# Masked eight-head attention with a shared projection, gathered over kept tokens

A Trainium2 kernel in Tile, and a series of changes to it. Each change is traced through the code, then its result is given.

`early` counts and ranks the kept tokens of all 8 batches, and `late` gathers their rows of `x` by indirect DMA, transposes them on the Tensor engine and projects them with one weight matrix that serves as query, key and value. The main loop walks 32 pairs `(b, pr)` of a batch and two heads, and inside each pair five key chunks: score matmuls, an `AF.Exp` activation with row sums, and value matmuls into two `av` banks. `plan` places the loading, searching, gathering and output work of neighbouring batches as ranked tasks in these `(b, pr, c)` slots. Tile derives the waits from the tile accesses in code order, while `note`, `open_slot` and `pass_gate` add the one kind of wait it is asked for by hand, between matmuls of different row tiles into one bank. A flag computed at the end selects a fallback over all tokens.

## The inputs

The reference program's inputs, by name, type and shape:

~~~text
x: float32 [8, 512, 1024]
cond_2048: float32 [8, 1024]
L0_cond_Wq: float32 [512, 512]
L0_cond_Wo: float32 [512, 512]
~~~

## The kernel

This version passes the check below. Parts that the changes do not touch are left out, as marked.

~~~python
import math
from collections import defaultdict, deque
from contextlib import ExitStack
import concourse.bass as bass
import concourse.tile as tile
from concourse import mybir
from concourse.masks import make_identity
from concourse._compat import with_exitstack
F32 = mybir.dt.float32
I32 = mybir.dt.int32
AF = mybir.ActivationFunctionType
ALU = mybir.AluOpType
AX = mybir.AxisListType
PSUM = bass.MemoryType.PSUM
DRAM = bass.MemoryType.DRAM
NH = 8
NEG = -1e30
BIG = 3.0e38
Q = 32
SHORT = 536
LONG = 576
TINY = 1e-26
@with_exitstack
def attention_of_all_tokens(ctx, tc, x, mask, out, ident, wqT, woT):
    nc = tc.nc
    B, D, T = x.shape
    P = 128
    DK = D // NH
    SCALE = 1.0 / math.sqrt(DK)
    ND = D // P
    NT = T // P
    NB = 512
    NN = T // NB
    G = NB // P
    A = P // Q
    sb = ctx.enter_context(tc.tile_pool(name="gsb", bufs=2))
    ps = ctx.enter_context(tc.tile_pool(name="gps", bufs=2, space=PSUM))
    dr = ctx.enter_context(tc.tile_pool(name="gdr", bufs=2, space=DRAM))
    def bank(name):
        return ps.tile([P, NB], F32, tag="t", name=name, bufs=4)
    xs, cqs, ncs, npens = {}, {}, {}, {}
    def load_batch(b):
        xs[b] = []
        for c in range(ND):
            xt = sb.tile([P, T], F32, tag="x", name=f"x_{b}_{c}", bufs=ND)
            nc.sync.dma_start(xt, x[b, c * P : (c + 1) * P, :])
            xs[b].append(xt)
    def load_mask(b):
        cq = sb.tile([P, NT], F32, tag="cq", name=f"cq_{b}")
        with nc.allow_non_contiguous_dma(reason="a column of the mask"):
            nc.sync.dma_start(cq, mask[b].rearrange("(t p) -> p t", p=P))
        n = sb.tile([P, NB], F32, tag="nc", name=f"nc_{b}")
# ... lines 53 to 58 left out
        npen = sb.tile([P, T], F32, tag="npen", name=f"npen_{b}")
# ... lines 60 to 63 left out
    def prep_tasks(b, pr):
        nm = f"{b}_{pr}"
        qT = sb.tile([P, T], F32, tag="qT", name=f"qT_{nm}", bufs=1)
        def project(n):
            cols = slice(n * NB, (n + 1) * NB)
            pq = bank(f"pq_{nm}_{n}")
            for dc in range(ND):
                nc.tensor.matmul(
                    pq,
                    wqT[:, dc, pr * P : (pr + 1) * P],
                    xs[b][dc][:, cols],
                    start=(dc == 0),
                    stop=(dc == ND - 1),
                )
            nc.scalar.copy(qT[:, cols], pq)
            if n < NN - 1:
                return
            for h in range(2):
                rows = slice(h * DK, (h + 1) * DK)
                q2 = sb.tile([P, T], F32, tag="q2", name=f"q2_{nm}_{h}", bufs=3)
                nc.sync.dma_start(q2[0:DK, :], qT[rows, :])
                nc.sync.dma_start(q2[DK:P, 0:NB], qT[rows, NB:T])
                nc.sync.dma_start(q2[DK:P, NB:T], qT[rows, 0:NB])
                k2 = sb.tile([P, NB], F32, tag="k2", name=f"k2_{nm}_{h}", bufs=3)
                nc.gpsimd.tensor_tensor(k2, q2[:, 0:NB], ncs[b], ALU.mult)
                q2s[b, pr, h], k2s[b, pr, h] = q2, k2
        def values():
            v = sb.tile([P, T], F32, tag="v", name=f"v_{nm}", bufs=1)
# ... lines 92 to 94 left out
            vds[b, pr] = dr.tile([P, T], F32, tag="vd", name=f"vd_{nm}", bufs=3)
# ... lines 96 to 98 left out
    def spread(b, pr, h):
        if (b, pr) not in vds:
            return
        v4 = sb.tile([P, DK, T // Q], F32, tag="v4", name=f"v4_{b}_{pr}_{h}", bufs=2)
        for a in range(A):
            nc.sync.dma_start(
                v4[a * Q : (a + 1) * Q, :, :].rearrange("i (d j) b -> i d (j b)", d=2),
                vds[b, pr][h * DK : (h + 1) * DK, :].rearrange("(d i) n -> i d n", i=Q),
            )
        v4s[b, pr, h] = v4
    es, rs, sums, ris, tes, rbs, cTs, avs = {}, {}, {}, {}, {}, {}, {}, {}
    def scores(u):
        b, pr, h, c = u
        nm = "%d_%d_%d_%d" % u
        q2, k2 = q2s[b, pr, h], k2s[b, pr, h]
        s = ps.tile([P, T], F32, tag="s", name=f"s_{nm}")
        for r in range(2):
            at = (c * P + r * NB) % T
            nc.tensor.matmul(
                s[:, r * NB : (r + 1) * NB],
                q2[r * DK : (r + 1) * DK, at : at + P],
                k2[r * DK : (r + 1) * DK, :],
                start=True,
                stop=True,
            )
        if c == 0:
            sums[b, pr, h] = sb.tile([P, NT], F32, tag="sum", name=f"sum_{nm}")
            rs[b, pr, h] = sb.tile([P, T // Q, NT, Q], F32, tag="r", name=f"r_{nm}")
        e = sb.tile([P, T], F32, tag="e", name=f"e_{nm}", bufs=3)
        least = sb.tile([P, 1], F32, tag="least", name=f"least_{nm}", bufs=4)
        nc.vector.tensor_tensor_reduce(
            e, s, npens[b], cqs[b][:, c : c + 1], BIG, ALU.add, ALU.min, least
        )
        nc.scalar.activation(
            e, e, AF.Exp, bias=least, scale=-1.0, accum_out=sums[b, pr, h][:, c : c + 1]
        )
        es[u] = e
    def turn(u):
        b, pr, h, c = u
        nc.vector.transpose(
            rs[b, pr, h][:, :, c, :], es.pop(u).rearrange("p (b j) -> p b j", j=Q)
        )
    def invert(head):
        ris[head] = sb.tile([P, NT], F32, tag="ri", name="ri_%d_%d_%d" % head)
        nc.vector.reciprocal(ris[head], sums.pop(head))
    def shares(head):
# ... lines 145 to 149 left out
        rt = sb.tile([NT, P], F32, tag="rt", name=f"rt_{nm}")
        nc.scalar.copy(rt, pt[:NT, :P])
        row = dr.tile([NT, P], F32, tag="row", name=f"row_{nm}")
        nc.sync.dma_start(row, rt)
        if h == 0:
            rbs[b, pr] = sb.tile([P, T], F32, tag="rb", name=f"rb_{nm}", bufs=1)
# ... lines 156 to 159 left out
    def attend(head, part):
# ... lines 161 to 180 left out
        if h == 0:
            tes[b, pr] = [
                sb.tile([P, NT, A, Q], F32, tag=f"te{m}", name=f"te{m}_{nm}", bufs=1)
                for m in range(2)
            ]
            cTs[b, pr] = [
                sb.tile([P, NB], F32, tag="cT", name=f"cT_{nm}_{n}", bufs=10) for n in range(NN)
# ... lines 188 to 207 left out
    def output(b, ec, n):
        nm = f"{b}_{ec}_{n}"
        cols = slice(n * NB, (n + 1) * NB)
        xr = sb.tile([P, NB], F32, tag="xr", name=f"xr_{nm}")
# ... lines 212 to 221 left out
        o = sb.tile([P, NB], F32, tag="o", name=f"o_{nm}")
# ... lines 223 to 270 left out
def attention_of_kept_tokens(ctx, tc, x, mask, wq, wo, out, ident, wqT, woT, verdict, flag):
    nc = tc.nc
    B, D, T = x.shape
    P = 128
    DK = D // NH
    SCALE = 1.0 / math.sqrt(DK)
    ND = D // P
    NT = T // P
    NB = 512
    NN = T // NB
    G = NB // P
    A = P // Q
    NQ = 4
    NC = -(-LONG // P)
    LAST = NC - 1
    LP = LAST * P
    W = NC * P
    assert LP < SHORT < LONG == LP + DK and DK == P // 2
    NK = KH = END = 0
    sizes, places = [], []
    heads = [slice(h * DK, (h + 1) * DK) for h in range(2)]
    def fit_to(n):
        nonlocal NK, KH, END
        NK, KH, END = n, n // 2, n - LP
        assert max(Q, END) in (Q, DK)
        sizes[:] = [P] * LAST + [END]
        places[:] = [slice(END + c * P, END + (c + 1) * P) for c in range(LAST)] + [slice(0, END)]
    sb = ctx.enter_context(tc.tile_pool(name="fsb", bufs=2))
    ps = ctx.enter_context(tc.tile_pool(name="fps", bufs=2, space=PSUM))
    dr = ctx.enter_context(tc.tile_pool(name="fdr", bufs=2, space=DRAM))
    keep = ctx.enter_context(tc.tile_pool(name="keep", bufs=1))
    quadrant = keep.tile([P, A], F32, name="quadrant")
    within = keep.tile([P, Q], F32, name="within")
    key = keep.tile([P, NC], F32, name="key")
    kept = keep.tile([P, B], F32, name="kept")
    origin = keep.tile([P, B, NT], I32, name="origin")
    placed = keep.tile([P, B, NT], F32, name="placed")
    block_origin = keep.tile([P, NT], I32, name="block_origin")
    pads = keep.tile([P, B, NC], F32, name="pads")
    pens = keep.tile([P, B, NC], F32, name="pens")
    blanks = keep.tile([P, B, NC], F32, name="blanks")
    low = keep.tile([P, 2, LAST], F32, name="low")
    lowest = keep.tile([P, DK], F32, name="lowest")
    sums = [keep.tile([P, 2, NC], F32, name=f"sums_{i}") for i in range(2)]
    ris = [keep.tile([P, Q], F32, name=f"ris_{i}") for i in range(2)]
    homes = [keep.tile([B * NT, P], F32, name=f"home_{i}") for i in range(2)]
    seen = {}
    ranks = dr.tile([B * NT, P], F32, name="ranks", bufs=1)
    rows_of_x = [dr.tile([T + 1, D], F32, name=f"xd_{b}", bufs=1) for b in range(B)]
    def bank(name, tag="t"):
        return ps.tile([P, NB], F32, tag=tag, name=name, bufs=2)
# ... lines 322 to 324 left out
    def load_piece(b, r, d, queue=None):
        if r == 0 and d == 0:
            xs[b] = []
        if d == 0:
            xs[b].append(sb.tile([P, ND, NB], F32, tag="x", name=f"x_{b}_{r}", bufs=NN))
        rows = x[b, d * P : (d + 1) * P, r * NB : (r + 1) * NB]
        (queue or nc.sync).dma_start(xs[b][r][:, d, :], rows)
    def turn_first(i):
        n = T // NQ
        if i == 0:
            seen["xt"] = sb.tile([P, D // Q, T // A], F32, tag="whole", name="xt_0", bufs=1)
# ... lines 336 to 346 left out
    def turn(b, i):
        n = T // NQ
        r, at = divmod(i * n, NB)
        xt = sb.tile([P, n // Q, P], F32, tag="xt", name=f"xt_{b}_{i}", bufs=2)
# ... lines 351 to 363 left out
    def end_rows(b, queue=None):
        (queue or nc.gpsimd).dma_start(
            rows_of_x[b][T, :].rearrange("(a f) -> a f", a=Q), seen["zero"]
        )
    def add_features(b, i):
        r, d = divmod(i, ND)
        if i == 0:
            xbars[b] = (sb if b else keep).tile([P, ND, NN], F32, tag=f"xbar_{min(b, 1)}", name=f"xbar_{b}")
        junk = sb.tile([P, NB], F32, tag="junka", name=f"junka_{b}_{i}", bufs=1)
        nc.scalar.activation(junk, xs[b][r][:, d, :], AF.Copy, accum_out=xbars[b][:, d, r : r + 1])
    def mean_of(b):
        total = sb.tile([P, ND], F32, tag="total", name=f"total_{b}")
        nc.vector.tensor_tensor(total, xbars[b][:, :, 0], xbars[b][:, :, 1], ALU.add)
        xmeans[b] = sb.tile([P, ND, A], F32, tag="mean", name=f"mean_{b}")
        nc.vector.tensor_tensor(
            xmeans[b],
            total.unsqueeze(2).to_broadcast([P, ND, A]),
            quadrant.unsqueeze(1).to_broadcast([P, ND, A]),
            ALU.mult,
        )
    def place_ranks(b):
        rank = sb.tile([P, T], F32, tag="rank", name=f"rank_{b}", bufs=1)
        found = sb.tile([P, NC], F32, tag="found", name=f"found_{b}")
        if b:
            source = sb.tile([P, NC], I32, tag="source", name=f"source_{b}")
        else:
            source = keep.tile([P, NC], I32, name="source_0")
# ... lines 391 to 397 left out
    def search(b, i):
        rank, found, source = searches[b]
        junk = sb.tile([P, T], F32, tag="junk", name=f"junk_{b}_{i}", bufs=1)
        col = slice(i, i + 1)
        n = T - i * P
        nc.vector.tensor_scalar(
            junk[:, :n], rank[:, i * P :], key[:, col], 0.0, ALU.is_le, ALU.add, accum_out=found[:, col]
        )
        nc.vector.tensor_scalar(source[:, col], found[:, col], float(i * P), None, ALU.add)
    def wait_for_values(pair):
        tick = sb.tile([1, 2], F32, tag="tick", name="tick_%d_%d" % pair)
        nc.gpsimd.tensor_copy(tick, vs[pair][0:1, 0, DK - 1 : DK + 1])
    def gather(b, i):
        n = sizes[i]
        if i == 0:
            xins[b] = {}
        xin = sb.tile([P, D], F32, tag="xin", name=f"xin_{b}_{i}", bufs=NC)
        nc.gpsimd.indirect_dma_start(
            out=xin[:n, :],
            out_offset=None,
            in_=rows_of_x[b],
            in_offset=bass.IndirectOffsetOnAxis(ap=searches[b][2][:n, i : i + 1], axis=0),
        )
        xins[b][i] = xin
    def collect(b, i, tag="t", copy=None):
        n = sizes[i]
        xin = xins[b][i]
        pt = bank(f"xc_{b}_{i}", tag)
        for d in range(ND):
            nc.tensor.transpose(
                pt[:, d * n : (d + 1) * n], xin[:n, d * P : (d + 1) * P], ident[:n, :n]
            )
        (copy or nc.vector.tensor_copy)(
            xcs[b][:, :, i * P : i * P + n],
            pt[:, : ND * n].rearrange("p (d n) -> p d n", d=ND),
        )
    def put_mean(b):
        xcs[b] = sb.tile([P, ND, NK + 1], F32, tag="xc", name=f"xc_{b}", bufs=2)
        pm = bank(f"mean_{b}")
        for d in range(ND):
            nc.tensor.matmul(
# ... lines 439 to 443 left out
    def place_queries(pair, tag="t"):
# ... lines 445 to 447 left out
        qTs[pair] = sb.tile([P, n], F32, tag="qT", name=f"qT_{b}_{pr}", bufs=2)
        pqs[pair] = [bank(f"pq_{b}_{pr}_{hf}", tag) for hf in range(2)]
    def project_first(pair):
# ... lines 451 to 462 left out
        take_queries(pair)
    def project(pair, cross, tag="t"):
        b, pr = pair
        if not cross:
            place_queries(pair, tag)
        for d in range(ND):
            for r in range(2):
                rows = slice(r * DK, (r + 1) * DK)
                hf = r ^ cross
                n = KH + hf
                for h in range(2):
                    at = pr * P + h * DK
                    mm = nc.tensor.matmul(
                        pqs[pair][hf][heads[h], :n],
                        wqT[rows, d, at : at + DK],
                        xcs[b][rows, d, hf * KH : hf * KH + n],
                        start=(not cross and d == 0),
                        stop=(cross == 1 and d == ND - 1),
                    )
                    if cross:
                        pass_gate(mm)
        if cross:
            take_queries(pair)
    def take_queries(pair):
# ... lines 487 to 496 left out
        qms[pair] = sb.tile([P, 1], F32, tag="qm", name=f"qm_{b}_{pr}", bufs=4)
        nc.vector.tensor_copy(qms[pair], hi[:, KH : KH + 1])
    def turn_values(pair):
        nm = "%d_%d" % pair
        qT = qTs[pair]
        v = vs[pair] = sb.tile([P, NC, P], F32, tag="v", name=f"v_{nm}", bufs=2)
# ... lines 503 to 521 left out
    def square(pair):
        sq = sb.tile([P, NC, P], F32, tag="sq", name="sq_%d_%d" % pair, bufs=1)
        nc.scalar.activation(sq, vs[pair], AF.Square)
        return sq
    def top_of(pair, sq):
        nm = "%d_%d" % pair
        lengths = sb.tile([P, 2 * NC], F32, tag="len", name=f"len_{nm}")
# ... lines 529 to 534 left out
        tops[pair] = sb.tile([P, 1], F32, tag="top", name=f"top_{nm}")
        nc.vector.tensor_reduce(tops[pair], lengths, axis=AX.X, op=ALU.max)
    def bias_of(pair):
# ... lines 538 to 551 left out
        m = sb.tile([P, 3], F32, tag="m", name=f"m_{nm}")
# ... lines 553 to 556 left out
        biases[pair] = sb.tile([P, NC], F32, tag="bias", name=f"bias_{nm}")
        nc.vector.tensor_scalar(biases[pair], pens[:, b, :], m, None, ALU.add)
    def blank_share(pair):
        b, pr = pair
        nm = f"{b}_{pr}"
        share = sb.tile([P, NC], F32, tag="share", name=f"share_{nm}")
# ... lines 563 to 570 left out
    def note(read):
        reader[0] = reader[0] or read.ins.name
    def open_slot():
        gate[0] = reader[0] or reader[1]
        reader[0] = None
    def pass_gate(mm):
        if gate[0]:
            tc.add_manual_dep(mm.ins, gate[0], behind, reason="other row tiles' banks")
            gate[0] = None
    def scores(pair, c):
        qT, nm = qTs[pair], "%d_%d_%d" % (*pair, c)
        acc = sums[pair[1] % 2]
        if c < LAST:
            e = sb.tile([P, 2, 2, KH], F32, tag="e", name=f"e_{nm}", bufs=4)
            s = [ps.tile([P, 2, NB], F32, tag="s", name=f"s_{nm}_{h}") for h in range(2)]
            for hf in range(2):
                for h in range(2):
                    for r in range(2):
                        to = slice(r * DK, (r + 1) * DK)
                        at = c * P + r * DK
                        nc.tensor.matmul(
                            s[h][to, hf, :KH],
                            qT[heads[h], at : at + DK],
                            qT[heads[h], hf * KH : (hf + 1) * KH],
                            start=True,
                            stop=True,
                        )
            of = [t[:, :, :KH] for t in s]
        else:
            e = sb.tile([P, 2, KH], F32, tag="el", name=f"el_{nm}")
            s = ps.tile([P, 2, NB], F32, tag="s", name=f"s_{nm}")
            for h in range(2):
                for hf in range(2):
                    to = slice(hf * DK, (hf + 1) * DK)
                    nc.tensor.matmul(
                        s[to, h, :KH],
                        qT[heads[h], LP : LP + DK],
                        qT[heads[h], hf * KH : (hf + 1) * KH],
                        start=True,
                        stop=True,
                    )
            of = [s[:, h, :KH] for h in range(2)]
        for h in range(2):
            act = nc.scalar.activation(
                e[:, h],
                of[h],
                AF.Exp,
                bias=biases[pair][:, c : c + 1],
                scale=SCALE,
                accum_out=acc[:, h, c : c + 1],
            )
            if h == 0:
                reader[1] = act.ins.name
        es[pair, c] = e
    def weigh(pair, c, cross):
        v, e = vs[pair], es[pair, c]
        first = (pair, c) not in begun
        begun.add((pair, c))
        if c == 0 and first:
            avs[pair] = [bank("av_%d_%d_%d" % (*pair, hf), "av") for hf in range(2)]
        for r in range(2):
            rows = slice(r * DK, (r + 1) * DK)
            hf = r ^ cross
            for h in range(2):
                mm = nc.tensor.matmul(
                    avs[pair][hf][heads[h], :KH],
                    v[rows, c, heads[h]],
                    e[rows, h, hf, :] if c < LAST else e[rows, h, :],
                    start=(c == 0 and first),
                    stop=(c == LAST),
                )
                pass_gate(mm)
    def weigh_behind(pair, before, c):
        cross = c in (2, 4)
        if c == 0:
            if before:
                weigh(before, LAST - 1, cross)
                weigh(before, LAST, cross)
            return
        if c > 1:
            weigh(pair, c - 2, cross)
        weigh(pair, c - 1, cross)
    def place_contexts(pair):
        b, pr = pair
        half = (b, pr // 2)
        if pr % 2 == 0:
            n = LP + max(Q, END)
            halves[half] = sb.tile([P, 2, n], F32, tag="cT", name="cT_%d_%d" % half, bufs=ND)
# ... lines 659 to 665 left out
    def end_values_last(pair):
        cT = place_contexts(pair)
        for hf, av in enumerate(avs.pop(pair)):
            if hf:
                sum_last(pair)
            cols = slice(hf * KH, (hf + 1) * KH)
            nc.vector.tensor_tensor(cT[:, cols], av[:, :KH], rbs[pair][:, cols], ALU.mult)
        mean_last(pair)
    def mean_last(pair):
        cT = cTs[pair]
        n = cT.shape[1] - NK + 1
        nc.vector.tensor_copy(cT[:, NK - 1 :], qms.pop(pair).to_broadcast([P, n]))
    def spread(pair, inv):
        rb = rbs[pair] = sb.tile([P, W], F32, tag="rb", name="rb_%d_%d" % pair)
        for at, n in ((0, LAST), (LAST, 1)):
            pt = bank("rb_%d_%d" % (pair[1], at))
            for i in range(n):
                for h in range(2):
                    nc.tensor.matmul(
                        pt[h * DK : (h + 1) * DK, i * P : (i + 1) * P],
                        inv[:, h, at + i : at + i + 1].to_broadcast([P, DK]),
                        ident,
                        start=True,
                        stop=True,
                    )
            note(nc.scalar.copy(rb[:, at * P : (at + n) * P], pt[:, : n * P]))
    def inverses(pair):
        b, pr = pair
        acc, ri = sums[pr % 2], ris[pr % 2]
        nc.vector.tensor_tensor(
            acc, acc, shares.pop(pair).unsqueeze(1).to_broadcast([P, 2, NC]), ALU.add
        )
        nc.vector.tensor_tensor(low, low, acc[:, :, :LAST], ALU.min)
        nc.vector.tensor_scalar(acc[:, :, :LAST], acc[:, :, :LAST], TINY, None, ALU.max)
        inv = ri[:, : 2 * NC].rearrange("p (h c) -> p h c", h=2)
        nc.vector.reciprocal(inv[:, :, :LAST], acc[:, :, :LAST])
        nc.vector.tensor_copy(inv[:, :, LAST], acc[:, :, LAST])
        return inv
    def invert(pair):
        b, pr = pair
        inverses(pair)
        ri = ris[pr % 2]
        rt = sb.tile([P, Q], F32, tag="rt", name=f"rt_{b}_{pr}")
        nc.vector.transpose(rt, ri)
        row = dr.tile([2, NC, A, Q], F32, tag="row", name=f"row_{b}_{pr}")
        for a in range(A):
            nc.gpsimd.dma_start(
                row[:, :, a, :].rearrange("h c j -> (h c) j"), rt[a * Q : a * Q + 2 * NC, :]
            )
        inverted[pair] = row
    def load_inverses(pair):
        b, pr = pair
        row = inverted.pop(pair)
        rb = sb.tile([P, W], F32, tag="rb", name=f"rb_{b}_{pr}")
# ... lines 720 to 738 left out
    def place_outputs(b):
        if b not in ods:
            ods[b] = dr.tile([NK, D], F32, tag="od", name=f"od_{b}")
        return ods[b]
    def output(b, i, k=0, of=1):
# ... lines 744 to 746 left out
        if k == 0:
            pos[b, i] = sb.tile([P, D], F32, tag="oc", name=f"oc_{b}_{i}", bufs=ND)
# ... lines 749 to 764 left out
        for j in range(parts):
            nc.gpsimd.dma_start(od[places[i], j * w : (j + 1) * w], oc[j * n : j * n + sizes[i], :w])
    def mix_weights(k):
        m = 2 * P
        at = lambda i, j: woT[:, 2 * i : 2 * i + 2, j * m : (j + 1) * m]
# ... lines 770 to 772 left out
    def quarter(b, i, j):
        return halves[b, j][:, :, i * 2 * P : (i + 1) * 2 * P]
    def mix_contexts(b, k):
        if k == 3:
            mixes[b, 3] = mixes[b, 1]
        else:
            mixes[b, k] = sb.tile([P, 2, 2 * P], F32, tag="mix", name=f"mix_{b}_{k}")
# ... lines 780 to 787 left out
    def half_product(b, k):
# ... lines 789 to 811 left out
        if k == 1:
            sides[b, 1] = sb.tile([P, D], F32, tag="oc", name=f"side_{b}_1", bufs=ND)
# ... lines 814 to 817 left out
        if k in (5, 6):
            sides[b, k] = sb.tile([P, D], F32, tag="oc", name=f"side_{b}_{k}", bufs=ND)
# ... lines 820 to 822 left out
        if (b, row) not in joined:
            joined[b, row] = sb.tile([P, 2, D], F32, tag="joined", name=f"joined_{b}_{row}")
        to = joined[b, row]
        def join(col, other):
            cols = slice(col * m, (col + 1) * m)
            note(nc.vector.tensor_tensor(to[:, :, cols], po, side(other), ALU.add))
# ... lines 829 to 834 left out
        elif row:
            nc.vector.tensor_tensor(side(6), po, side(6), ALU.add)
        whole = k == 3 or row and (b, 8) in sides
        sides[b, 8] = sides.get((b, 8)) or bool(row) or None
        if sides[b, 8] is None:
            del sides[b, 8]
        if whole:
            od = place_outputs(b)
            first = places[2 * row].start
            nc.gpsimd.dma_start(
                od[first : first + m, :].rearrange("(t p) e -> p t e", p=P), to
            )
    partials = {}
    def plain(pr):
        return woT[:, pr, :].rearrange("p (a d f) -> p d a f", a=A, d=ND)
    def last_products(b, i, prs, po):
        n = max(Q, sizes[i])
        for pr in prs:
            first, last = pr == prs[0], pr == prs[-1]
            if i < LAST:
                to = po.rearrange("p (d a f) -> p d a f", a=A, d=ND)
                nc.tensor.matmul(
                    to, cTs[b, pr][:, i * P : i * P + n], plain(pr), start=first, stop=last
                )
                continue
            w = D * n // P
            for j in range(P // n):
                nc.tensor.matmul(
                    po[j * n : (j + 1) * n, :w].rearrange("p (d a f) -> p d a f", a=A, f=Q),
                    cTs[b, pr][:, i * P : i * P + n],
                    plain(pr)[:, j * (w // P) : (j + 1) * (w // P)],
                    start=first,
                    stop=last,
                )
    def width(i):
        return D * max(Q, sizes[i]) // P
    def begin_output(b, i):
        po = bank(f"pa_{b}_{i}")
        last_products(b, i, range(ND - 1), po)
        pa = sb.tile([P, D], F32, tag="xin", name=f"pa_{b}_{i}", bufs=NC)
        note(nc.scalar.copy(pa[:, : width(i)], po[:, : width(i)]))
        partials[i] = pa
    def end_output(b, i, tag):
        n, w = max(Q, sizes[i]), width(i)
        od = place_outputs(b)
        po = bank(f"po_{b}_{i}", tag)
        last_products(b, i, [ND - 1], po)
        tag = "oc" if i < LAST else "short"
        oc = sb.tile([P, w], F32, tag=tag, name=f"oc_{b}_{i}", bufs=ND if i < LAST else 1)
        nc.vector.tensor_tensor(oc[:, :w], po[:, :w], partials[i][:, :w], ALU.add)
        if i < LAST:
            nc.sync.dma_start(od[places[i], :], oc)
            return
        for j in range(P // n):
            (nc.scalar, nc.sync)[j % 2].dma_start(
                od[places[i], j * w : (j + 1) * w], oc[j * n : j * n + sizes[i], :w]
            )
    def place_blocks():
# ... lines 893 to 898 left out
    def in_blocks(t):
        return t.rearrange("(k f) (a n) -> a f k n", f=Q, a=A)
    def load_rows(b, i):
        g = sb.tile([P, D], F32, tag="g", name=f"g_{b}_{i}", bufs=NT)
# ... lines 903 to 909 left out
    def finish_blocks(b, i):
        if i == 0:
            wholes[b] = sb.tile([P, D // Q, T // A], F32, tag="whole", name=f"whole_{b}", bufs=1)
# ... lines 913 to 920 left out
            def store(a):
                nc.sync.dma_start(
                    in_blocks(out[b])[a][:, :, cols], whole[a * Q : (a + 1) * Q, :, cols]
                )
            stores[0].extend(lambda a=a: store(a) for a in range(A))
    def fetch_last(b):
        for i in range(NT):
            tag, bufs = ("xin", NC) if i < NC else ("g", NT)
            g = sb.tile([P, D], F32, tag=tag, name=f"g_{b}_{i}", bufs=bufs)
            rows = min(NK, END + (i + 1) * P)
            nc.gpsimd.indirect_dma_start(
                out=g,
                out_offset=None,
                in_=ods[b][0:rows, :],
                in_offset=bass.IndirectOffsetOnAxis(ap=origin[:, b, i : i + 1], axis=0),
            )
            gs[b, i] = g
    def fetch(b, i):
        nc.gpsimd.indirect_dma_start(
            out=gs[b, i],
# ... lines 941 to 958 left out
    def issue_stores(n=1):
        for store in stores[1]:
            store()
        stores[1] = stores[0][:n]
        stores[0] = stores[0][n:]
    pairs = [(b, pr) for b in range(B) for pr in range(ND)]
    def load_weights(w, nm, queue=None):
        ws = []
        for e in range(ND):
            t = sb.tile([P, D], F32, tag="g", name=f"{nm}_{e}", bufs=NT)
# ... lines 969 to 971 left out
    def load_outputs():
        t = weights["mix"] = weights.get("mix") or keep.tile([P, ND, D], F32, name="wo")
        for e in range(ND):
            nc.sync.dma_start(t[:, e, :], wo[e * P : (e + 1) * P, :])
        return [t[:, e, :] for e in range(ND)]
# ... lines 977 to 999 left out
    def early():
        BC = B * NT
        mrow = keep.tile([BC, P], F32, name="mrow")
# ... lines 1003 to 1007 left out
        seen["zero"] = keep.tile([Q, D // Q], F32, name="zero")
# ... lines 1009 to 1011 left out
        ones = keep.tile([P, P], F32, name="ones")
        nc.gpsimd.memset(ones, 1.0)
        upto = keep.tile([P, P], F32, name="upto")
        before = keep.tile([BC, B, NT], F32, name="before")
        same = keep.tile([BC, B], F32, name="same")
        def where(t, src, pattern, op, base, mult):
            nc.gpsimd.affine_select(
                t, src, pattern=pattern, compare_op=op, fill=0.0, base=base, channel_multiplier=mult
            )
# ... lines 1021 to 1036 left out
        totals = keep.tile([BC, 2], F32, name="totals")
        spread = keep.tile([BC, 2, P], F32, name="spread")
        odd = keep.tile([BC, P], F32, name="odd")
# ... lines 1040 to 1046 left out
        mcol = keep.tile([P, BC], F32, name="mcol")
# ... lines 1048 to 1056 left out
        rank = keep.tile([BC, P], F32, name="rank_row")
        nc.scalar.copy(rank, pr[:BC, :P])
        nc.vector.tensor_copy(kept, pk[:, 0:B])
        most = keep.tile([P, 2], F32, name="most")
# ... lines 1061 to 1094 left out
    def load_mixed():
        BC = B * NT
# ... lines 1097 to 1099 left out
        mixed = seen["mixed"] = keep.tile([BC, P], F32, tag="mixed", name="mixed")
# ... lines 1101 to 1104 left out
    def turn_mixed():
        BC = B * NT
# ... lines 1107 to 1112 left out
    def rank_mixed():
        BC = B * NT
# ... lines 1115 to 1123 left out
        rank = seen["rank"] = keep.tile([BC, P], F32, tag="mixed_rank", name="mixed_rank")
# ... lines 1125 to 1139 left out
    def place_all():
        BC = B * NT
# ... lines 1142 to 1148 left out
    def turn_places():
        BC = B * NT
# ... lines 1151 to 1154 left out
    def plan():
        todo = defaultdict(list)
        held = {}
        def put(b, pr, c, task, *args, rank=0):
            todo[b, pr, c].append((rank, task, args))
        def squares(pair):
            held[pair] = square(pair)
        def bias_and_share(pair):
            bias_of(pair)
            blank_share(pair)
# ... lines 1165 to 1172 left out
        for n in range(1, B):
# ... lines 1174 to 1180 left out
            else:
                b = n - 2
                if n == 2:
                    loads = [(0, 1, i) for i in range(NC)] + [(0, 2, i) for i in range(3)]
                    turns = [(0, 2, 3), (0, 2, 4), (0, 3, 1), (0, 3, 3)]
                    feats = [(0, 2, 3)] * 2 + [(0, 2, 4)] * 2
                    feats += [(0, 3, 0), (0, 3, 1), (0, 3, 2), (0, 3, 4)]
                else:
                    loads = [(b, 0, i) for i in range(4)]
                    loads += [(b, 1, 0), (b, 1, 2), (b, 1, 4), (b, 2, 0)]
                    turns = [(b, 1, 1), (b, 2, 1), (b, 2, 3), (b, 3, 1)]
                    feats = [(b, 1, 1), (b, 1, 4), (b, 2, 1), (b, 2, 4), (b, 2, 4)]
                    feats += [(b, 3, 1), (b, 3, 4), (b, 3, 4)]
# ... lines 1194 to 1196 left out
                finds = [(b + 1, 0, c) for c in (0, 1, 3, 4, 2)]
                takes = [(b + 1, 0, 0), (b + 1, 0, 1), (b + 1, 0, 3), (b + 1, 1, 0), (b + 1, 0, 3)]
                for pr in range(ND - 1):
                    put(b + 1, pr, 3, wait_for_values, (b + 1, pr + 1), rank=1)
                means, mean = (b + 1, 0, 1), (b + 1, 0, 3)
                turned = [(b + 1, 1, 3)] * 2 + [(b + 1, 2, 3)] * 2 + [(b + 1, 1, 3)]
            for i in range(NQ):
                put(*turns[i], turn, n, i, rank=6.8 if turns[i][2] == LAST - 1 else 1)
# ... lines 1205 to 1207 left out
            for i in range(NC):
                put(*finds[i], search, n, i, rank=4.6 if n > 1 and finds[i][2] == LAST else 0)
                put(*takes[i], gather, n, i, rank=2)
                if i in (0, 2):
                    put(*turned[i], collect, n, i, rank=7)
                else:
                    put(*turned[i], collect, n, i, "t", nc.scalar.copy, rank=7.2)
            put(*means, mean_of, n)
            put(*mean, put_mean, n, rank=6.5)
        for b in range(B - 1):
            nxt = b + 1
            steps = ((1, 2), (6, 5), (7, 4, LAST + P), (3,))
            at = [(nxt, 1), (nxt, 2), (nxt, 3), (nxt + 1, 0)]
            if b == B - 3:
                steps = ((1, 2), (6, 5, LAST + P), (7, 3, 4))
            elif b == B - 2:
                steps = ((1, 2, 6, 5, 4, 7, 3, LAST + P),)
            for i, step in enumerate(steps):
                for k in step:
                    task, k = (output, k - P) if k > P else (half_product, k)
                    put(*at[i], 3, task, b, k, rank=7.1)
                    if b == B - 2 and task is half_product and k == 5:
                        for j in (2, 3):
                            put(*at[i], 3, mix_contexts, b, j, rank=7.1)
            if b < B - 2:
                put(nxt, 1, 3, mix_contexts, b, 0, rank=6.8)
                put(nxt, 1, 3, mix_contexts, b, 1, rank=6.8)
                put(nxt, 3, 2, mix_contexts, b, 2, rank=5.5)
                put(nxt, 3, 2, mix_contexts, b, 3, rank=5.5)
            else:
                for k in range(2):
                    put(nxt, 1, 1 + k, mix_contexts, b, k, rank=5.5)
            if b < B - 3:
                after = [(nxt + 1, i // NC, i % NC) for i in range(4 * NC)]
                firsts = after[3:]
                slots = [(1, 3)] * 3 + [(2, 0)] + [(2, 3)] * 3 + [(3, 0)]
                slots = [(nxt + 1, *at) for at in slots]
                ends = [(2, 0), (2, 3), (2, 3), (2, 4), (3, 0), (3, 3), (3, 3), (3, 3)]
                ends = [(nxt + 1, *at) for at in ends]
            elif b == B - 3:
                firsts = [(nxt, 2 + i // NC, i % NC) for i in range(2, 2 + NT)]
                slots = [(nxt + 1, 0, i // 2) for i in range(NT)]
                ends = [(1, 0), (1, 0)] + [(1, 3)] * (NT - 2)
                ends = [(nxt + 1, *at) for at in ends]
            else:
                firsts = [(nxt, 1 + i // NC, i % NC) for i in range(NT)]
                slots = [(2, 1), (2, 1), (2, 2), (2, 3), (2, 4), (3, 0), (3, 0), (3, 1)]
                slots = [(nxt, *at) for at in slots]
                ends = [(nxt, 3, c) for c in (0, 0, 3, 3, 3, 3, 3, 3)]
            for i in range(NT):
                put(*firsts[i], load_rows, b, i, rank=1)
                put(*slots[i], fetch, b, i, rank=3)
            for i, at in enumerate(ends):
                put(*at, finish_blocks, b, i, rank=(2, 2, 2, 6.8, 4.5)[at[2]])
        last = B - 1
        for i in (LAST, 0, 1, 2):
            put(last, 3, 3 + (i == 2), begin_output, last, i, rank=7)
        for k in range(ND):
            put(*((0, 3, 1), (0, 3, 2), (0, 3, 3), (1, 1, 2))[k], mix_weights, k, rank=5.5)
# ... lines 1267 to 1273 left out
        put(0, 2, 2, place_blocks, rank=0)
        return todo
    def late(n):
        fit_to(n)
        ods.clear()
        begun.clear()
        sides.clear()
        joined.clear()
        reader[:] = None, None
        mean_of(0)
        for i in range(NC):
            gather(0, i)
        count_blanks()
        end_rows(1)
        for r in range(NN):
            for d in range(ND):
                load_piece(1, r, d, nc.gpsimd)
        load_mixed()
        put_mean(0)
        if n != SHORT:
            load_outputs()
        turn_outputs(0, "av")
        for i in range(NC):
            if i < ND - 1:
# ... lines 1298 to 1304 left out
        for i in range(ND, ND + 2):
            add_features(1, i)
        project(pairs[1], 0, "av")
        open_slot()
        top_of(pairs[0], sq)
        bias_of(pairs[0])
        blank_share(pairs[0])
        todo = plan()
        settled = defaultdict(list)
        for p in range(len(pairs) - 2):
            settled[p + 1, LAST].append(pairs[p])
        inv = None
        for p, pair in enumerate(pairs):
            b, pr = pair
            before = pairs[p - 1] if p else None
            final = p + 1 == len(pairs)
            for c in range(NC):
                scores(pair, c)
                open_slot()
                if c == 0 and not final:
                    project(pairs[p + 1], int(p == 0))
                weigh_behind(pair, before, c)
                if c == 0 and before:
                    end_values(before)
                    if final:
                        inv = inverses(before)
                    else:
                        invert(before)
                tasks = sorted(todo[b, pr, c], key=lambda t: t[0])
                for rank, task, args in tasks:
                    if rank < 5:
                        task(*args)
                if final and c == 1:
                    spread(before, inv)
                    contexts(before)
                for rank, task, args in tasks:
                    if rank >= 5:
                        task(*args)
                for earlier in settled[p, c]:
                    contexts(earlier)
                issue_stores(1 + (p >= len(pairs) - ND - 1))
                if before in inverted and c == 2:
                    load_inverses(before)
        while stores[0] or stores[1]:
            issue_stores()
        last = pairs[-1]
        open_slot()
        weigh_behind(None, last, 0)
        spread(last, inverses(last))
        begin_output(B - 1, LAST - 1)
        end_values_last(last)
        for j, i in enumerate((LAST, 0, 1, 2, 3)):
            end_output(B - 1, i, ("t", "av")[j % 2])
        worst = sb.tile([P, 2], F32, tag="worst", name="worst")
        nc.vector.tensor_reduce(
            worst[:, 0:1], low.rearrange("p h c -> p (h c)"), axis=AX.X, op=ALU.min
        )
        nc.vector.tensor_reduce(worst[:, 1:2], lowest, axis=AX.X, op=ALU.min)
        nc.vector.tensor_tensor(worst[:, 0:1], worst[:, 0:1], worst[:, 1:2], ALU.min)
        pt = bank("worst_t")
        nc.tensor.transpose(pt[:1, :P], worst[:, 0:1], ident)
        one = sb.tile([1, 1], F32, tag="one", name="one")
        nc.vector.tensor_reduce(one, pt[:1, :P], axis=AX.X, op=ALU.min)
        nc.vector.tensor_scalar(one, one, TINY, None, ALU.is_lt)
        nc.vector.tensor_copy(flag, one)
        fetch_last(B - 1)
        for i in range(NT):
            finish_tokens(B - 1, i)
    return early, late
@with_exitstack
def turn_all_weights(ctx, tc, weights, ident):
    nc = tc.nc
    P, ND, D = weights[0][1].shape
    sb = ctx.enter_context(tc.tile_pool(name="wsb", bufs=2 * ND))
    ps = ctx.enter_context(tc.tile_pool(name="wps", bufs=2, space=PSUM))
    for k, (w, wT) in enumerate(weights):
        rows = []
        for e in range(ND):
            t = sb.tile([P, D], F32, tag="w", name=f"w_{k}_{e}")
            nc.sync.dma_start(t, w[e * P : (e + 1) * P, :])
            rows.append(t)
        for d in range(ND):
            pt = ps.tile([P, D], F32, tag="wt", name=f"wt_{k}_{d}")
            for e in range(ND):
                nc.tensor.transpose(
                    pt[:, e * P : (e + 1) * P], rows[e][:, d * P : (d + 1) * P], ident
                )
            nc.scalar.copy(wT[:, d, :], pt)
@with_exitstack
def kernel_body(
# ... lines 1395 to 1397 left out
    mask: bass.AP,
    wq: bass.AP,
    wo: bass.AP,
    out: bass.AP,
):
    nc = tc.nc
    B, D, T = x.shape
    P = 128
    ND = D // P
    const = ctx.enter_context(tc.tile_pool(name="const", bufs=1))
    ident = const.tile([P, P], F32, name="ident")
    wqT = const.tile([P, ND, D], F32, name="wqT")
    woT = const.tile([P, ND, D], F32, name="woT")
    verdict = const.tile([P, 1], I32, name="verdict")
    flag = const.tile([1, 1], I32, name="flag")
    with ExitStack() as pools:
        early, late = attention_of_kept_tokens(
            pools, tc, x, mask, wq, wo, out, ident, wqT, woT, verdict, flag
        )
        with tc.manual_schedule():
            early()
        fit = nc.values_load(verdict[0:1, 0:1], min_val=0, max_val=2 * T)
        with tc.If(fit < SHORT) as short:
            with tc.manual_schedule():
                late(SHORT)
        with short.Else():
            with tc.If(fit < LONG):
                with tc.manual_schedule():
                    late(LONG)
    again = nc.values_load(flag[0:1, 0:1], min_val=0, max_val=1)
    with tc.If(again > 0):
        turn_all_weights(tc, [(wq, wqT), (wo, woT)], ident)
        attention_of_all_tokens(tc, x, mask, out, ident, wqT, woT)
_INS = ['x', 'cond_2048', 'L0_cond_Wq', 'L0_cond_Wo']
_OUTS = [((8, 512, 1024), 'float32')]
def kernel(**inputs):
    import numpy as _np
    import concourse.bacc as _bacc
    import concourse.tile as _tile
    from concourse import mybir as _mybir
    from concourse.bass_utils import run_bass_kernel_spmd as _run
    nc = _bacc.Bacc("TRN2", target_bir_lowering=False, num_devices=1)
    arrays, args = {}, []
    for name in _INS:
        a = _np.ascontiguousarray(inputs[name])
        arrays[f"in_{name}_dram"] = a
        args.append(nc.dram_tensor(f"in_{name}_dram", a.shape, _mybir.dt.from_np(a.dtype), kind="ExternalInput").ap())
    for i, (shape, dtype) in enumerate(_OUTS):
        dt = _mybir.dt.from_np(_np.dtype(dtype))
        args.append(nc.dram_tensor(f"out_{i}_dram", shape, dt, kind="ExternalOutput").ap())
    with _tile.TileContext(nc) as tc:
        kernel_body(tc, *args)
    r = _run(nc, [arrays], core_ids=[0])
    got = tuple(r.results[0][f"out_{i}_dram"] for i in range(len(_OUTS)))
    return got[0]
~~~

## The check

Each version is built for the chip and then run in the instruction-level simulator with its race detector on. The run must end, and the outputs must be finite and agree with the reference within bounds. A version can fail by a data race (a PSUM bank conflict among them), a semaphore race, a deadlock, NaN or inf, wrong values, a read of memory that it has not written, or a refusal by the build. The simulator fills memory that was never written with NaN and refuses most reads of bytes that still belong to an earlier tile. Tile gives a tile its slot at its first write; tiles of one tag take their slots in the order in which the code first writes them, while other ready work may be reordered; a deadlock over slots is found when the kernel is built.

## Change 1, to the kernel above

~~~diff
--- before.py
+++ after.py
@@ -410,7 +410,7 @@
     def gather(b, i):
         n = sizes[i]
         if i == 0:
-            xins[b] = {}
+            xins[b] = []
         xin = sb.tile([P, D], F32, tag="xin", name=f"xin_{b}_{i}", bufs=NC)
         nc.gpsimd.indirect_dma_start(
             out=xin[:n, :],
@@ -418,7 +418,7 @@
             in_=rows_of_x[b],
             in_offset=bass.IndirectOffsetOnAxis(ap=searches[b][2][:n, i : i + 1], axis=0),
         )
-        xins[b][i] = xin
+        xins[b].append(xin)
     def collect(b, i, tag="t", copy=None):
         n = sizes[i]
         xin = xins[b][i]
~~~

The change turns `xins[b]` from a dict keyed by `i` into a list that `gather` appends to and `collect` still indexes with `i`. Two things are to be checked: whether `gather` runs in increasing `i` for every batch, so that `xins[b][i]` is the tile of gather `i`, and whether `collect` transposes only the `sizes[i]` rows that were written in its `xin`.

For every `n` above 1, `takes = [(b + 1, 0, 0), (b + 1, 0, 1), (b + 1, 0, 3), (b + 1, 1, 0), (b + 1, 0, 3)]` places the gathers, with `b + 1` equal to `n - 1`. Gathers 2 and 4 share slot `(n - 1, 0, 3)`; gather 3 stands in `(n - 1, 1, 0)`, one pair later. `late` walks `pairs` in order with `c` inside, so the appends come in the order 0, 1, 2, 4, 3. `xins[n][3]` is the tile of gather 4, and `xins[n][4]` is that of gather 3.

In `late(SHORT)` `sizes` is four times 128 and then 24. `collect(n, 4)` comes before `collect(n, 3)`, at `(n - 1, 1, 3)`. All five tiles are appended by then, so no index fails, and 24 rows of chunk 3 go into the columns of chunk 4. `collect(n, 3)`, at `(n - 1, 2, 3)`, transposes 128 rows of a tile in which gather 4 wrote 24.

The other 104 tokens of chunk 3 reach `xcs[n]` nowhere, so batches 2 to 7 project and attend over the wrong tokens.

Verdict: it gives wrong values.

Result: the version gave wrong values.

~~~text
output 0 (8, 512, 1024): relative error 3.004e-01 (under 2e-2 is asked for); farthest at (6, 231, 507): 3.7003543376922607 for -1.8900749683380127
~~~

## Change 2, to the kernel above

This one passes the check and is taken as given; a later change starts from it.

~~~diff
--- before.py
+++ after.py
@@ -410,7 +410,7 @@
     def gather(b, i):
         n = sizes[i]
         if i == 0:
-            xins[b] = {}
+            xins[b] = []
         xin = sb.tile([P, D], F32, tag="xin", name=f"xin_{b}_{i}", bufs=NC)
         nc.gpsimd.indirect_dma_start(
             out=xin[:n, :],
@@ -418,7 +418,7 @@
             in_=rows_of_x[b],
             in_offset=bass.IndirectOffsetOnAxis(ap=searches[b][2][:n, i : i + 1], axis=0),
         )
-        xins[b][i] = xin
+        xins[b].append(xin)
     def collect(b, i, tag="t", copy=None):
         n = sizes[i]
         xin = xins[b][i]
@@ -1194,10 +1194,9 @@
                 for i in range(NN * A):
                     put(*loads[i], load_piece, n, i // A, i % A)
                 put(b, 2, 0, load_ranks, n)
-                finds = [(b + 1, 0, c) for c in (0, 1, 3, 4, 2)]
-                takes = [(b + 1, 0, 0), (b + 1, 0, 1), (b + 1, 0, 3), (b + 1, 1, 0), (b + 1, 0, 3)]
-                for pr in range(ND - 1):
-                    put(b + 1, pr, 3, wait_for_values, (b + 1, pr + 1), rank=1)
+                finds = [(b + 1, 0, min(i, 3)) for i in range(NC)]
+                takes = [(b + 1, 0, 0)] + [(b + 1, 0, 3)] * (NC - 1)
+                put(b + 1, 0, 3, wait_for_values, (b + 1, 1), rank=1)
                 means, mean = (b + 1, 0, 1), (b + 1, 0, 3)
                 turned = [(b + 1, 1, 3)] * 2 + [(b + 1, 2, 3)] * 2 + [(b + 1, 1, 3)]
             for i in range(NQ):
@@ -1206,7 +1205,7 @@
                 if feats[i]:
                     put(*feats[i], add_features, n, i, rank=1)
             for i in range(NC):
-                put(*finds[i], search, n, i, rank=4.6 if n > 1 and finds[i][2] == LAST else 0)
+                put(*finds[i], search, n, i)
                 put(*takes[i], gather, n, i, rank=2)
                 if i in (0, 2):
                     put(*turned[i], collect, n, i, rank=7)
@@ -1221,7 +1220,7 @@
             if b == B - 3:
                 steps = ((1, 2), (6, 5, LAST + P), (7, 3, 4))
             elif b == B - 2:
-                steps = ((1, 2, 6, 5, 4, 7, 3, LAST + P),)
+                steps = ((1, LAST + P, 2, 6, 5, 7, 3, 4),)
             for i, step in enumerate(steps):
                 for k in step:
                     task, k = (output, k - P) if k > P else (half_product, k)
@@ -1239,9 +1238,7 @@
                     put(nxt, 1, 1 + k, mix_contexts, b, k, rank=5.5)
             if b < B - 3:
                 after = [(nxt + 1, i // NC, i % NC) for i in range(4 * NC)]
-                firsts = after[3:]
-                slots = [(1, 3)] * 3 + [(2, 0)] + [(2, 3)] * 3 + [(3, 0)]
-                slots = [(nxt + 1, *at) for at in slots]
+                firsts, slots = after[3:], after[6:]
                 ends = [(2, 0), (2, 3), (2, 3), (2, 4), (3, 0), (3, 3), (3, 3), (3, 3)]
                 ends = [(nxt + 1, *at) for at in ends]
             elif b == B - 3:
~~~

## Change 3, on top of change 2

~~~diff
--- before.py
+++ after.py
@@ -1220,7 +1220,7 @@
             if b == B - 3:
                 steps = ((1, 2), (6, 5, LAST + P), (7, 3, 4))
             elif b == B - 2:
-                steps = ((1, LAST + P, 2, 6, 5, 7, 3, 4),)
+                steps = ((1, 2, 6, 5, 4, 7, 3, LAST + P),)
             for i, step in enumerate(steps):
                 for k in step:
                     task, k = (output, k - P) if k > P else (half_product, k)
@@ -1260,7 +1260,7 @@
         for i in (LAST, 0, 1, 2):
             put(last, 3, 3 + (i == 2), begin_output, last, i, rank=7)
         for k in range(ND):
-            put(*((0, 3, 1), (0, 3, 2), (0, 3, 3), (1, 1, 2))[k], mix_weights, k, rank=5.5)
+            put(0, 3, 2 + k // 2, mix_weights, k, rank=7)
         put(0, 0, 1, turn_mixed, rank=7)
         put(0, 0, 3, rank_mixed, rank=3)
         put(0, 0, 4, load_ranks, 1)
@@ -1274,8 +1274,6 @@
         fit_to(n)
         ods.clear()
         begun.clear()
-        sides.clear()
-        joined.clear()
         reader[:] = None, None
         mean_of(0)
         for i in range(NC):
~~~

The change restores an earlier product order for batch `B - 2`, moves the `mix_weights` tasks, and removes `sides.clear()` and `joined.clear()` from `late`. Two things are to be checked: whether `late(LONG)` starts with no entry of `sides` or `joined` left by `late(SHORT)`, and whether all four `mix_weights` results are written before `half_product(0, k)` reads them.

`kernel_body` obtains `early, late` from one call, so `late(SHORT)` and `late(LONG)` share the dicts `joined` and `sides`. `half_product` makes a `joined` tile only under `if (b, row) not in joined:`, and no printed line now removes an entry of `joined`. `late(LONG)` therefore finds `joined[0, 0]` and `joined[0, 1]` of `late(SHORT)` and uses them again as `to`.

The four `mix_weights` tasks stand in slots `(0, 3, 2)` and `(0, 3, 3)`. The first `half_product(0, k)` stands in `(1, 1, 3)`, behind all four, so that order holds.

Tag `joined` has the pool's 2 slots, and a slot is freed only when every access of its tile is done. In `late(SHORT)` batch 0 takes both. The third tile is the first one of batch 1, and its first write in `join` waits for one of them. Both are held for accesses in `late(LONG)`, which stands behind `late(SHORT)`, which cannot pass that write. The circle is closed when the kernel is built. The stale `sides[b, 8]` also makes `whole` true too early in `late(LONG)`, but the build stops before anything runs.

Verdict: it deadlocks.

Result: the version deadlocked.

~~~text
DeadlockException: Deadlock detected!
Tile joined_1_0_3095 (needed by I-3096, InstTensorTensor from kernel.py::828) is waiting for a slot of tag 'joined' of pool 'fsb' (bufs=2); all of that tag's slots are held by joined_0_0_2008, joined_0_1_2507.
If the tiles on a line above must be live at the same time, raise bufs= for their tag or give some of them another tag.
  line 1443, in kernel: with _tile.TileContext(nc) as tc:
~~~

## Change 4, to the kernel above

This one passes the check and is taken as given; later changes start from it.

~~~diff
--- before.py
+++ after.py
@@ -407,6 +407,9 @@
     def wait_for_values(pair):
         tick = sb.tile([1, 2], F32, tag="tick", name="tick_%d_%d" % pair)
         nc.gpsimd.tensor_copy(tick, vs[pair][0:1, 0, DK - 1 : DK + 1])
+    def wait_for_bias(pair):
+        tick = sb.tile([1, 2], F32, tag="tock", name="tock_%d_%d" % pair)
+        nc.gpsimd.tensor_copy(tick, biases[pair][0:1, 0:2])
     def gather(b, i):
         n = sizes[i]
         if i == 0:
@@ -1194,8 +1197,11 @@
                 for i in range(NN * A):
                     put(*loads[i], load_piece, n, i // A, i % A)
                 put(b, 2, 0, load_ranks, n)
-                finds = [(b + 1, 0, c) for c in (0, 1, 3, 4, 2)]
-                takes = [(b + 1, 0, 0), (b + 1, 0, 1), (b + 1, 0, 3), (b + 1, 1, 0), (b + 1, 0, 3)]
+                finds = [(b, 3, 4)] + [(b + 1, 0, c) for c in (0, 3, 4, 2)]
+                takes = [(b + 1, 0, 0), (b + 1, 0, 0), (b + 1, 0, 3), (b + 1, 1, 0), (b + 1, 0, 3)]
+                ahead = (0, 3)
+                for pr in range(ND):
+                    put(b + 1, pr, 0, wait_for_bias, (b + 1, pr), rank=-2)
                 for pr in range(ND - 1):
                     put(b + 1, pr, 3, wait_for_values, (b + 1, pr + 1), rank=1)
                 means, mean = (b + 1, 0, 1), (b + 1, 0, 3)
@@ -1207,7 +1213,7 @@
                     put(*feats[i], add_features, n, i, rank=1)
             for i in range(NC):
                 put(*finds[i], search, n, i, rank=4.6 if n > 1 and finds[i][2] == LAST else 0)
-                put(*takes[i], gather, n, i, rank=2)
+                put(*takes[i], gather, n, i, rank=-1 if n > 1 and i in ahead else 2)
                 if i in (0, 2):
                     put(*turned[i], collect, n, i, rank=7)
                 else:
@@ -1256,7 +1262,8 @@
                 ends = [(nxt, 3, c) for c in (0, 0, 3, 3, 3, 3, 3, 3)]
             for i in range(NT):
                 put(*firsts[i], load_rows, b, i, rank=1)
-                put(*slots[i], fetch, b, i, rank=3)
+                alone = b < B - 3 and slots[i][2] == 0
+                put(*slots[i], fetch, b, i, rank=-1 if alone else 3)
             for i, at in enumerate(ends):
                 put(*at, finish_blocks, b, i, rank=(2, 2, 2, 6.8, 4.5)[at[2]])
         last = B - 1
@@ -1321,6 +1328,10 @@
             for c in range(NC):
                 scores(pair, c)
                 open_slot()
+                tasks = sorted(todo[b, pr, c], key=lambda t: t[0])
+                for rank, task, args in tasks:
+                    if rank < 0:
+                        task(*args)
                 if c == 0 and not final:
                     project(pairs[p + 1], int(p == 0))
                 weigh_behind(pair, before, c)
@@ -1330,9 +1341,8 @@
                         inv = inverses(before)
                     else:
                         invert(before)
-                tasks = sorted(todo[b, pr, c], key=lambda t: t[0])
                 for rank, task, args in tasks:
-                    if rank < 5:
+                    if 0 <= rank < 5:
                         task(*args)
                 if final and c == 1:
                     spread(before, inv)
@@ -1353,19 +1363,21 @@
         spread(last, inverses(last))
         begin_output(B - 1, LAST - 1)
         end_values_last(last)
-        for j, i in enumerate((LAST, 0, 1, 2, 3)):
-            end_output(B - 1, i, ("t", "av")[j % 2])
         worst = sb.tile([P, 2], F32, tag="worst", name="worst")
         nc.vector.tensor_reduce(
             worst[:, 0:1], low.rearrange("p h c -> p (h c)"), axis=AX.X, op=ALU.min
         )
         nc.vector.tensor_reduce(worst[:, 1:2], lowest, axis=AX.X, op=ALU.min)
         nc.vector.tensor_tensor(worst[:, 0:1], worst[:, 0:1], worst[:, 1:2], ALU.min)
-        pt = bank("worst_t")
-        nc.tensor.transpose(pt[:1, :P], worst[:, 0:1], ident)
-        one = sb.tile([1, 1], F32, tag="one", name="one")
-        nc.vector.tensor_reduce(one, pt[:1, :P], axis=AX.X, op=ALU.min)
-        nc.vector.tensor_scalar(one, one, TINY, None, ALU.is_lt)
+        for j, i in enumerate((LAST, 0, 1, 2, 3)):
+            end_output(B - 1, i, ("t", "av")[j % 2])
+            if i == LAST:
+                pt = ps.tile([P, 2, NB], F32, tag="s", name="worst_t")
+                nc.tensor.transpose(pt[:1, 0, :P], worst[:, 0:1], ident)
+            elif i == 1:
+                one = sb.tile([1, 1], F32, tag="one", name="one")
+                nc.vector.tensor_reduce(one, pt[:1, 0, :P], axis=AX.X, op=ALU.min)
+                nc.vector.tensor_scalar(one, one, TINY, None, ALU.is_lt)
         nc.vector.tensor_copy(flag, one)
         fetch_last(B - 1)
         for i in range(NT):
@@ -1410,24 +1422,30 @@
     woT = const.tile([P, ND, D], F32, name="woT")
     verdict = const.tile([P, 1], I32, name="verdict")
     flag = const.tile([1, 1], I32, name="flag")
+    def kept_tokens(pools):
+        return attention_of_kept_tokens(
+            pools, tc, x, mask, wq, wo, out, ident, wqT, woT, verdict, flag
+        )
     with ExitStack() as pools:
-        early, late = attention_of_kept_tokens(
-            pools, tc, x, mask, wq, wo, out, ident, wqT, woT, verdict, flag
-        )
+        early, late = kept_tokens(pools)
         with tc.manual_schedule():
             early()
         fit = nc.values_load(verdict[0:1, 0:1], min_val=0, max_val=2 * T)
-        with tc.If(fit < SHORT) as short:
+        with tc.If(fit < SHORT):
             with tc.manual_schedule():
                 late(SHORT)
-        with short.Else():
-            with tc.If(fit < LONG):
-                with tc.manual_schedule():
-                    late(LONG)
     again = nc.values_load(flag[0:1, 0:1], min_val=0, max_val=1)
     with tc.If(again > 0):
-        turn_all_weights(tc, [(wq, wqT), (wo, woT)], ident)
-        attention_of_all_tokens(tc, x, mask, out, ident, wqT, woT)
+        with tc.If(fit < LONG):
+            with ExitStack() as pools:
+                early, late = kept_tokens(pools)
+                with tc.manual_schedule():
+                    early()
+                    late(LONG)
+        once_more = nc.values_load(flag[0:1, 0:1], min_val=0, max_val=1)
+        with tc.If(once_more > 0):
+            turn_all_weights(tc, [(wq, wqT), (wo, woT)], ident)
+            attention_of_all_tokens(tc, x, mask, out, ident, wqT, woT)
 _INS = ['x', 'cond_2048', 'L0_cond_Wq', 'L0_cond_Wo']
 _OUTS = [((8, 512, 1024), 'float32')]
 def kernel(**inputs):
~~~

## Change 5, on top of change 4

~~~diff
--- before.py
+++ after.py
@@ -640,10 +640,14 @@
                     v[rows, c, heads[h]],
                     e[rows, h, hf, :] if c < LAST else e[rows, h, :],
                     start=(c == 0 and first),
-                    stop=(c == LAST),
+                    stop=bool(cross and c == LAST - 1) if pair == pairs[-1] else c == LAST,
                 )
                 pass_gate(mm)
     def weigh_behind(pair, before, c):
+        if c and pair == pairs[-1]:
+            for k in {LAST: (0,), 1: (0,), 2: (LAST, 1), 3: (1, 2)}[c]:
+                weigh(pair, k, c in (1, 3))
+            return
         cross = c in (2, 4)
         if c == 0:
             if before:
@@ -877,6 +881,12 @@
         pa = sb.tile([P, D], F32, tag="xin", name=f"pa_{b}_{i}", bufs=NC)
         note(nc.scalar.copy(pa[:, : width(i)], po[:, : width(i)]))
         partials[i] = pa
+    def whole_output(b, i):
+        po = ps.tile([P, 2, NB], F32, tag="s", name=f"po_{b}_{i}")[:, 0, :]
+        last_products(b, i, range(ND), po)
+        oc = sb.tile([P, D], F32, tag="oc", name=f"oc_{b}_{i}", bufs=ND)
+        nc.scalar.copy(oc, po)
+        nc.sync.dma_start(place_outputs(b)[places[i], :], oc)
     def end_output(b, i, tag):
         n, w = max(Q, sizes[i]), width(i)
         od = place_outputs(b)
@@ -1266,9 +1276,6 @@
                 put(*slots[i], fetch, b, i, rank=-1 if alone else 3)
             for i, at in enumerate(ends):
                 put(*at, finish_blocks, b, i, rank=(2, 2, 2, 6.8, 4.5)[at[2]])
-        last = B - 1
-        for i in (LAST, 0, 1, 2):
-            put(last, 3, 3 + (i == 2), begin_output, last, i, rank=7)
         for k in range(ND):
             put(*((0, 3, 1), (0, 3, 2), (0, 3, 3), (1, 1, 2))[k], mix_weights, k, rank=5.5)
         put(0, 0, 1, turn_mixed, rank=7)
@@ -1325,7 +1332,7 @@
             b, pr = pair
             before = pairs[p - 1] if p else None
             final = p + 1 == len(pairs)
-            for c in range(NC):
+            for c in (0, LAST, 1, 2, 3) if final else range(NC):
                 scores(pair, c)
                 open_slot()
                 tasks = sorted(todo[b, pr, c], key=lambda t: t[0])
@@ -1358,25 +1365,30 @@
         while stores[0] or stores[1]:
             issue_stores()
         last = pairs[-1]
+        inv = inverses(last)
         open_slot()
-        weigh_behind(None, last, 0)
-        spread(last, inverses(last))
-        begin_output(B - 1, LAST - 1)
+        for k in (LAST - 2, LAST - 1):
+            weigh(last, k, 0)
+        begin_output(B - 1, LAST)
+        open_slot()
+        weigh(last, LAST - 1, 1)
+        spread(last, inv)
         end_values_last(last)
+        whole_output(B - 1, 0)
+        end_output(B - 1, LAST, "t")
         worst = sb.tile([P, 2], F32, tag="worst", name="worst")
         nc.vector.tensor_reduce(
             worst[:, 0:1], low.rearrange("p h c -> p (h c)"), axis=AX.X, op=ALU.min
         )
         nc.vector.tensor_reduce(worst[:, 1:2], lowest, axis=AX.X, op=ALU.min)
         nc.vector.tensor_tensor(worst[:, 0:1], worst[:, 0:1], worst[:, 1:2], ALU.min)
-        for j, i in enumerate((LAST, 0, 1, 2, 3)):
-            end_output(B - 1, i, ("t", "av")[j % 2])
-            if i == LAST:
-                pt = ps.tile([P, 2, NB], F32, tag="s", name="worst_t")
-                nc.tensor.transpose(pt[:1, 0, :P], worst[:, 0:1], ident)
-            elif i == 1:
+        for i in range(1, LAST):
+            whole_output(B - 1, i)
+            if i == 1:
+                pt = bank("worst_t")
+                nc.tensor.transpose(pt[:1, :P], worst[:, 0:1], ident)
                 one = sb.tile([1, 1], F32, tag="one", name="one")
-                nc.vector.tensor_reduce(one, pt[:1, 0, :P], axis=AX.X, op=ALU.min)
+                nc.vector.tensor_reduce(one, pt[:1, :P], axis=AX.X, op=ALU.min)
                 nc.vector.tensor_scalar(one, one, TINY, None, ALU.is_lt)
         nc.vector.tensor_copy(flag, one)
         fetch_last(B - 1)
~~~

The change reorders the final pair's chunks and weighing, and replaces most split final outputs with `whole_output`. Two things are to be checked: whether the final pair's `weigh` calls add every chunk exactly once to each half of `avs`, starting first and stopping last, and whether the gate before `weigh(last, LAST - 2, 0)` names a reader that follows the preceding crossed matmuls into the same banks.

The final pair takes `c` in the order 0, `LAST`, 1, 2, 3. It weighs chunk 0 uncrossed, 0 crossed, `LAST` and 1 uncrossed, 1 and 2 crossed, then behind the loop 2 and 3 uncrossed and 3 crossed. With `hf = r ^ cross`, chunks 0 to 3 reach each half from both row ranges, and `LAST` reaches each once. The start is on the first, the stop on the last, so the sum is complete.

Half 0 is written by rows 0-63 uncrossed and rows 64-127 crossed. The Trainium skill's page "PSUM — Partial Sum Buffer" makes such row tiles in one bank and quadrant collide unless software orders them.

In slot 3 `scores` issues eight matmuls; `reader[1]`, its first activation, needs the sixth. With the `begin_output` tasks deleted, no printed `note` follows that slot's weighing: `spread` stands in slot 1, `half_product(6, k)` in pair `(7, 1)`. `open_slot` therefore takes `reader[1]`. Chunk 2's crossed matmul into half 0 comes 2 + 4 + 3 = 9 matmuls after that sixth, so the gate leaves it unordered against `weigh(last, LAST - 2, 0)`.

Verdict: it fails with a data race.

Result: the version failed with a data race.

~~~text
PsumBankConflict: PSUM bank conflict (core 0): PE WRITE(av_7_3_0_8980) and the earlier PE WRITE(av_7_3_0_8980) both use PSUM bank 2, partitions 0-31, and nothing orders them: the earlier instruction is PE instruction #4666 and engine PE is only synchronized with PE instructions through #4657. PSUM collision: two Tensor Engine matmuls from different row tiles (stationary operands at SBUF partitions 64 and 0, tiling mode 64x64) write the same PSUM bank quadrant (partitions 0-63 and 0-63) without ordering. The PE array runs different row tiles of one tiling mode concurrently; on trn2 this is NRT error 1004 (PSUM_COLLISION) at 4 or more fp32 columns per matmul and silently wrong sums at 1-2 columns. Order the two with a semaphore wait, or put them on different banks. (neuron-cc's scheduler fences such pairs, in a pass concourse does not run; Tile serializes the accesses to each PSUM bank.)
[cut]
~~~
